# A change to a kernel

A Trainium2 kernel in raw Bass. Each change is traced through the code before it is run; then its result is given, and at the end why.

## The inputs

From the reference program:

~~~python
kernel_name = 'mk_prb_d1_jaxref_r8_3b02d2'
~~~

The reference program's inputs, by name, type and shape:

~~~text
L0_attn_hidden_states: float32 [2, 512, 512]
L0_attn_in_proj_w: float32 [18560, 512]
L0_attn_conv_w: float32 [10240, 1, 4]
L0_attn_conv_b: float32 [10240]
L0_attn_dt_bias: float32 [128]
L0_attn_A_log: float32 [128]
L0_attn_D: float32 [128]
L0_attn_norm_weight: float32 [8192]
L0_attn_out_proj_w: float32 [512, 8192]
L0_ffn_W: float32 [512, 512]
L0_ffn_b: float32 [512]
L0_ffn_A: float32 [8, 512, 16]
L0_ffn_B: float32 [8, 16, 512]
L0_ffn_p_scores: float32 [8]
~~~

## The kernel

This version passes the check below. Parts that the changes do not touch are left out, as marked.

~~~python
from contextlib import ExitStack
import concourse.bass as bass
from concourse import mybir
F32 = mybir.dt.float32
F32R = mybir.dt.float32r
BF16 = mybir.dt.bfloat16
ALU = mybir.AluOpType
ACT = mybir.ActivationFunctionType
AX_X = mybir.AxisListType.X
P = 128
BATCH = 2
SEQ = 512
T = BATCH * SEQ
HID = 512
KT = HID // P
HEADS = 128
HD = 64
NS = 128
G = 8
INTER = HEADS * HD
TAPS = 4
CH = 128
NC = SEQ // CH
TC = T // CH
TILES = INTER // P
RG = 8
KG = TILES // RG
# ... lines 28 to 34 left out
PAR_B, PAR_C = TILES, TILES + G
W_BIAS, W_D = TAPS, TAPS + 1
CREDIT = 2
def mm3(pe, out, a_hi, a_lo, b_hi, b_lo, first, last):
    pe.matmul(out, a_hi, b_hi, start=first, stop=False)
    pe.matmul(out, a_hi, b_lo, start=False, stop=False)
    return pe.matmul(out, a_lo, b_hi, start=False, stop=last)
def layer_kernel(nc, x, w_pairs, w_dt, params, dt_bias, a_log, norm_w, w_out,
# ... lines 43 to 46 left out
    with ExitStack() as top:
        sems = ExitStack()
        top.enter_context(sems)
        def sem(name):
            return sems.enter_context(nc.semaphore(name))
        def alloc(stack):
            def sb(name, shape, dt=F32):
                return stack.enter_context(nc.sbuf_tensor(name, shape, dt))
# ... lines 55 to 57 left out
        ffn_stored, pieces_stored = sem("ffn_stored"), sem("pieces_stored")
        gated_stored = [sem(f"gated_stored{b}") for b in range(BATCH)]
        sb, _ = alloc(top)
        x_hi = sb("x_hi", [P, KT, T], F32R)
        x_lo = sb("x_lo", [P, KT, T], F32R)
        cb = sb("cb", [P, BATCH, G, NC, CH])
        yg = sb("yg", [P, BATCH, SEQ])
        nw = sb("nw", [P, TILES])
        nw_now = sb("nw_now", [P, 2, KG])
# ... lines 67 to 72 stand in the diff
        s4 = {n: sem("b4_" + n) for n in ("hi", "sq", "lo", "red", "sum_full", "ms", "root", "rs", "out_full", "added",
                                          "o_hi", "o_lo", "nw")}
        o_loaded = [sem(f"o_loaded{half}") for half in range(BATCH)]
        nw_loaded, first_loaded = sem("nw_loaded"), sem("first_loaded")
        LEND = 16
        def at4(n):
            return n + (1 + LEND)
# ... lines 80 to 82 left out
        with ExitStack() as front:
            sb, _ = alloc(front)
            ident = sb("ident", [P, P])
            tri = sb("tri", [P, P])
            par = sb("par", [P, TILES + 2 * G, 8])
# ... lines 88 to 97 left out
            bank = pb("bank", [P, 8, SEQ])
            proj_bank = bank[:, 0:2]
# ... lines 100 to 112 left out
            def project(pe, bank, slot, z, b):
                toks = slice(b * SEQ, (b + 1) * SEQ)
                for k in range(KT):
                    last = mm3(pe, bank, w_hi[:, slot, z, k], w_lo[:, slot, z, k],
                               x_hi[:, k, toks], x_lo[:, k, toks], k == 0, k == KT - 1)
                return last
            with ExitStack() as one:
# ... lines 120 to 127 left out
                after = sb("after", [P, P])
                ones = sb("ones", [P, P])
                wd = sb("wd", [P, KT, HEADS])
                wd_hi = sb("wd_hi", [P, KT, HEADS], F32R)
                wd_lo = sb("wd_lo", [P, KT, HEADS], F32R)
# ... lines 133 to 136 left out
                fa_hi = sb("fa_hi", [P, KT, EXPERTS * RANK], F32R)
                fa_lo = sb("fa_lo", [P, KT, EXPERTS * RANK], F32R)
                fb = sb("fb", [EXPERTS * RANK, HID])
                fp = sb("fp", [EXPERTS * RANK, 1])
                bias = sb("bias", [P, HID])
                ut = sb("ut", [P, T])
                junk = sb("junk", [P, HID])
# ... lines 144 to 150 stand in the diff
                x_loaded = [sem(f"x_loaded{i}") for i in range(4)]
                dtw_loaded, ffn_loaded = sem("dtw_loaded"), sem("ffn_loaded")
                masks = sem("masks")
# ... lines 154 to 159 stand in the diff
                dve1, mag_done, dt_done, a_done = sem("dve1"), sem("mag_done"), sem("dt_done"), sem("a_done")
                cst_full, cs_full, dec_full, whole_full = sem("cst_full"), sem("cs_full"), sem("dec_full"), sem("whole_full")
                decays, pieces_done, zx_done = sem("decays"), sem("pieces_done"), sem("zx_done")
# ... lines 163 to 165 left out
                def _(sp):
                    xv = x.rearrange("(c p) d -> p c d", p=P)
# ... lines 168 to 174 stand in the diff
                    sp.dma_start(fb[:], f_bm).then_inc(ffn_loaded, 16)
                    sp.dma_start(fp[:], f_p).then_inc(ffn_loaded, 16)
                    sp.dma_start(bias[:], f_b.partition_broadcast(P)).then_inc(ffn_loaded, 16)
                    sp.dma_start(par[:], params).then_inc(ffn_loaded, 16)
                    load_pair(sp, 0)
                    load_pair(sp, 1)
                    for c in range(TC):
                        sp.wait_ge(ffn_ready, c + 1)
                        sp.dma_start(ffn_dram[c * CH:(c + 1) * CH], m_sb[:, c]).then_inc(ffn_stored, 16)
# ... lines 184 to 217 left out
                def _(act):
# ... lines 219 to 226 left out
                    act.wait_ge(dtw_loaded, 48)
                    act.activation(wd_hi[:], wd[:], ACT.Copy).then_inc(hi1, 1)
# ... lines 229 to 232 left out
                    act.activation(fw_hi[:], fw[:], ACT.Copy).then_inc(hi1, 1)
                    act.activation(fa_hi[:], fa[:], ACT.Copy).then_inc(hi1, 1)
# ... lines 235 to 240 stand in the diff
                    act.wait_ge(mag_done, 1)
                    act.activation(mag, mag, ACT.Exp, scale=-1.0).then_inc(mag_done, 1)
                    for i in range(2):
                        act.wait_ge(u_full, i + 1)
                        act.activation(ut[:, bass.ts(i, SEQ)], bank[:, 2 + i], ACT.Copy, scale=fp[:]).then_inc(u_ready, 1)
                    for c in range(TC):
                        act.wait_ge(m_full, c + 1)
                        act.activation(m_sb[:, c], bank[:, 6 + c % 2], ACT.Copy).then_inc(m_done, 1)
# ... lines 249 to 267 left out
                def _(dve):
# ... lines 269 to 278 left out
                    def normalize(half):
# ... lines 280 to 292 left out
                        link(dve.scalar_tensor_tensor(ln[:, 2, four], ln[:, 3, four], 1.5, ln[:, 2, four], ALU.add, ALU.mult))
# ... lines 294 to 297 left out
                    normalize(1)
                    x_low(1)
# ... lines 300 to 310 stand in the diff
                    link(dve.reciprocal(sq, ratio))
                    z_out(0)
# ... lines 313 to 340 left out
                    for c in range(TC):
                        dve.wait_ge(zx_done, c + 1)
                        dve.scalar_tensor_tensor(m_sb[:, c], m_sb[:, c], gam[:, 0, c:c + 1], xt[:, c],
                                                 ALU.mult, ALU.add).then_inc(ffn_ready, 1)
                @block.tensor
                def _(pe):
                    pe.wait_ge(masks, 7)
                    for i in range(8):
                        k, half = i % KT, i // KT
                        pe.wait_ge(xn_ready, 4 * half + 4)
                        for c in range(4):
# ... lines 352 to 364 stand in the diff
                        for k in range(KT):
# ... lines 366 to 371 stand in the diff
                            pe.wait_ge(z_done, c - 1)
                            pe.wait_ge(m_done, c - 1)
                        for k in range(KT):
                            last = mm3(pe, bank[:, 4 + c % 2], x_hi[:, k, tok], x_lo[:, k, tok], fw_hi[:, k], fw_lo[:, k],
                                       k == 0, k == KT - 1)
                        last.then_inc(z_full, 1)
                        pe.wait_ge(u_ready, 1 + c // NC)
                        pe.matmul(bank[:, 6 + c % 2], ut[:, tok], fb[:], start=True, stop=True).then_inc(m_full, 1)
                    pe.wait_ge(dt_done, 1)
                    for c in range(TC):
                        last = pe.matmul(bank[:, c // NC, bass.ts(c % NC, HEADS)], after[:], dtr[:, c], start=True, stop=True)
                    last.then_inc(dec_full, 1)
                    pe.wait_ge(u_ready, 2)
                    for b in range(BATCH):
                        last = pe.matmul(bank[:, 2 + b], ones[:], dtr[:, NC * b:NC * (b + 1)], start=True, stop=True)
                    last.then_inc(whole_full, 1)
                    pe.wait_ge(z_done, TC)
                    for c in range(TC):
                        last = pe.matmul(bank[:, 4 + c // NC, bass.ts(c % NC, CH)], dtr[:, c], tri[:], start=True, stop=True)
                    last.then_inc(cst_full, 1)
                    pe.wait_ge(m_done, TC)
                    for c in range(TC):
                        last = pe.matmul(bank[:, 6 + c // NC, bass.ts(c % NC, HEADS)], tri[:], dtr[:, c], start=True, stop=True)
                    last.then_inc(cs_full, 1)
                    pe.wait_ge(ring["lo"], 1)
                    for f in range(4):
                        pe.wait_ge(decays, f + 1)
                        project(pe, bank[:, f], 0, f // 2, f % 2).then_inc(filled2, 1)
                bb.close()
# ... lines 401 to 411 stand in the diff
                sp.dma_start(seg_l[6:9, slot], rows.rearrange("h j n -> j h n")).then_inc(seg_loaded[slot], 16)
            def tap_first(act, dst, bank, now, done):
                act.activation(dst, bank, ACT.Identity, scale=now[:, TAPS - 1:TAPS],
                               bias=now[:, W_BIAS:W_BIAS + 1]).then_inc(done, 1)
            def taps_rest(dve, dst, bank, now, taps, before):
                for back in range(1, TAPS):
                    if back > 1:
                        dve.wait_ge(taps, before + back - 1)
# ... lines 420 to 425 stand in the diff
                par_now = sb("par_now2", [P, 2, 2, 8])
                fill_bank = [bank[:, f] for f in range(4)]
                turn_bank, cb_bank = bank[:, 4:6], bank[:, 6:8]
                tap0, taps, act_done = sem("tap0_2"), sem("taps2"), sem("silu2")
                turned, turned_read, cb_full, cb_read, c_kept, par_ready = sem("turned2"), sem("turned2_read"), sem("cb_full"), sem("cb_read"), sem("c_kept"), sem("par_ready2")
                bb = ExitStack()
                block = bb.enter_context(nc.Block())
                def rounds(eng, one_group):
                    with eng.Fori(0, G // 2 - 1) as r:
                        for k in range(2):
                            one_group(r * 2 + k, k)
                    for k in range(2):
                        one_group(G - 2 + k, k)
# ... lines 439 to 446 left out
                def _(pe):
# ... lines 448 to 455 left out
                    def products(g, k):
# ... lines 457 to 459 left out
                        for b in range(BATCH):
                            for c in range(NC - 1):
                                last = pe.transpose(turn_bank[:, b, bass.ts(c, CH)], bc[:, k, 1, bass.ts(NC * b + c, CH)], ident[:])
                            last.then_inc(turned, 1)
                        if not isinstance(g, int) or g >= 1:
                            pe.wait_ge(cb_read, g)
                        for c in range(TC):
                            last = pe.matmul(cb_bank[:, c // NC, bass.ts(c % NC, CH)], bc[:, k, 1, bass.ts(c, CH)],
                                             bc[:, k, 0, bass.ts(c, CH)], start=True, stop=True)
                        last.then_inc(cb_full, 1)
                    def one(g, k):
# ... lines 471 to 476 stand in the diff
                        one(r * 2 + 2, 0)
                    pe.wait_ge(ring["lo"], G + 1)
                    for b in range(BATCH):
# ... lines 480 to 485 stand in the diff
                        for f in range(4):
                            z, b = f // 2, f % 2
                            dst = bc[:, k, z, bass.ts(b, SEQ)]
                            act.wait_ge(filled2, g * 4 + f + 1)
                            if f == 0 and (not isinstance(g, int) or g >= 2):
                                act.wait_ge(cb_full, g - 1)
                                act.wait_ge(c_kept, g - 1)
                            if f == 0:
                                act.wait_ge(par_ready, g * 2 + 2)
                            tap_first(act, dst, fill_bank[f], par_now[:, k, z], tap0)
                            if f == 0:
                                if not isinstance(g, int) or g >= 1:
                                    split_hi(act, g + 1, 1 - k)
# ... lines 499 to 501 left out
                    def silu(g, k, f):
# ... lines 503 to 508 stand in the diff
                        convs(r * 2 + 2, 0)
# ... lines 510 to 515 stand in the diff
                        for f in range(4):
                            z, b = f // 2, f % 2
                            dve.wait_ge(tap0, g * 4 + f + 1)
                            taps_rest(dve, bc[:, k, z, bass.ts(b, SEQ)], fill_bank[f], par_now[:, k, z], taps,
                                      (g * 4 + f) * (TAPS - 1))
                    def keep(g, k):
                        for b in range(BATCH):
                            dve.wait_ge(turned, g * 2 + b + 1)
                            dve.tensor_scalar(b_tok[:, b, :, bass.ds(g, 1), :].rearrange("p c g n -> p c (g n)"),
                                              turn_bank[:, b, 0:(NC - 1) * CH].rearrange("p (c n) -> p c n", n=NS),
                                              1.0, None, ALU.mult).then_inc(turned_read, 1)
                        dve.wait_ge(cb_full, g + 1)
                        dve.tensor_tensor(cb[:, :, bass.ds(g, 1)].rearrange("p b g c l -> p b (g c) l"),
                                          cb_bank[:].rearrange("p b (c l) -> p b c l", l=CH),
                                          tri[:].rearrange("p (b c l) -> p b c l", b=1, c=1).to_broadcast([P, BATCH, NC, CH]),
                                          ALU.mult).then_inc(cb_read, 1)
# ... lines 532 to 537 stand in the diff
                    dve.wait_ge(pieces_stored, 16)
                    keep(0, 0)
# ... lines 540 to 545 stand in the diff
                    def take(g, k):
                        for z in range(2):
                            pool.tensor_copy(par_now[:, k, z], par[:, bass.ds((PAR_B if z else PAR_C) + g, 1)].rearrange("p a w -> p (a w)")).then_inc(par_ready, 1)
                    take(0, 0)
                    take(1, 1)
                    def one(g, k):
                        split_lo(pool, g + 2, k)
                        if not isinstance(g, int) or g + 2 < G:
                            pool.wait_ge(taps, (g * 4 + 4) * (TAPS - 1))
                            take(g + 2, k)
                        pool.wait_ge(act_done, g * 4 + 2)
# ... lines 557 to 584 stand in the diff
                            tile(r * BODY + q, q, True, True)
# ... lines 586 to 588 left out
                head = lambda a, t: a[:, :, bass.ds(t * 2, 2)].rearrange("p c (h o) -> p c h o", o=1)
# ... lines 590 to 593 left out
                def _(sp):
# ... lines 595 to 597 left out
                    def tile(t, q, more, more2):
# ... lines 599 to 606 left out
                        for half in range(BATCH):
                            if isinstance(t, int) and t == TILES - BODY + HALF:
                                sp.dma_start(o_half[half], w_out[0, :, half * HALF:(half + 1) * HALF]).then_inc(o_loaded[half], 16)
                            if more and not more2:
                                sp.dma_start(g_first[half], gated_dram[0:KG, :, bass.ts(half, CH)].rearrange("k p n -> p k n")).then_inc(first_loaded, 16)
# ... lines 612 to 618 stand in the diff
                                pe.wait_ge(ring["lo"], t + (G + 1))
                            if z == 0:
                                pe.wait_ge(s["gate_ready"], at("gate_ready", t * 2 + (b - 2)))
                            else:
                                pe.wait_ge(s["taps"], at("taps", t * 2 + b))
                        toks = slice(b * SEQ, (b + 1) * SEQ)
                        for k in ks:
                            last = mm3(pe, proj_bank[:, b], w_hi[:, slot, z, k], w_lo[:, slot, z, k],
                                       x_hi[:, k, toks], x_lo[:, k, toks], k == 0, k == KT - 1)
                        if ks[-1] == KT - 1:
                            last.then_inc(s["filled"] if z == 0 else gate_filled, 1)
                    def turn_hs(t, q, b):
# ... lines 631 to 633 left out
                        for c in range(NC):
                            last = pe.transpose(turn_bank[:, c], hs[:, q % 2, b, bass.ts(c, CH)], ident[:])
                        last.then_inc(s["hs_turned"], 1)
                    def segs(t, q, b):
# ... lines 638 to 641 left out
                        for c in range(NC):
                            last = pe.matmul(seg_bank[:, c], seg_s[:, q % 2, bass.ts(NC * b + c, CH)],
                                             seg_l[:, q % 2, :, bass.ts(NC * b + c, CH)], start=True, stop=True)
                        last.then_inc(s["seg_full"], 1)
                    def states(t, q, b):
# ... lines 647 to 649 left out
                        for c in range(NC - 1):
                            last = pe.matmul(state_bank[:, c], b_tok[:, b, c, q], xw[:, b, c], start=True, stop=True)
                        last.then_inc(s["states_full"], 1)
                    def diag(t, q, b):
# ... lines 654 to 657 left out
                        for c in range(NC):
                            for h in range(2):
                                last = pe.matmul(diag_bank[bass.ts(h, HD), c], xd[:, b, c, bass.ts(h, HD)],
                                                 em[:, b, h, c], start=True, stop=True)
                        last.then_inc(s["diag_full"], 1)
                    def off(t, q, b):
                        u = t * 2 + b
                        pe.wait_ge(s["prev_steps"], at("prev_steps", u))
                        pe.wait_ge(s["y_added"], at("y_added", u - 1))
                        for c in range(NC - 1):
                            last = pe.matmul(off_bank[:, c], c_ch[:, q, b, c], prev[:, b, c], start=True, stop=True)
                        last.then_inc(s["off_full"], 1)
                    def turn_y(t, q, b):
                        u = t * 2 + b
                        pe.wait_ge(s["y_ready"], at("y_ready", u))
                        for c in range(NC - 1):
# ... lines 674 to 681 stand in the diff
                        turn_hs(t, q, 1)
# ... lines 683 to 690 left out
                    def tile(t, q, more, more2):
# ... lines 692 to 707 left out
                        fill(t + 1, slot, 1, 1, range(2))
                        off(t, q, 1)
                        fill(t + 1, slot, 1, 1, range(2, KT))
                        turn_y(t, q, 1)
# ... lines 712 to 722 stand in the diff
                        act.wait_ge(s["diag_full"], at("diag_full", u - 2))
                        act.activation(seg_bank[:], seg_bank[:], ACT.Abs).then_inc(s["abs_done"], 1)
                        act.wait_ge(s["abs_done"], at("abs_done", u))
                        act.activation(em[:, b].rearrange("p h c l -> p c h l"), seg_bank[:], ACT.Exp, scale=-1.0).then_inc(s["exp_done"], 1)
                    def first_state(t, b):
                        u = t * 2 + b
# ... lines 729 to 744 stand in the diff
                        if more:
# ... lines 746 to 749 left out
                        if more2:
                            act.wait_ge(gate_filled, t * 2 + 2)
# ... lines 752 to 762 stand in the diff
                        u = t * 2 + 2 + b
# ... lines 764 to 770 stand in the diff
                        act.activation(gate[:, nxt, b], proj_bank[:, b], ACT.Silu).then_inc(s["gate_ready"], 1)
                    rounds(act, tile)
                    lend4(act, "o_hi")
                    act.wait_ge(s4["nw"], at4(0))
                    for half in range(BATCH):
                        act.wait_ge(o_loaded[half], 16)
                    act.wait_ge(gate_filled, 2 * TILES)
                    for i in range(KG):
# ... lines 779 to 789 stand in the diff
                        dve.wait_ge(s["diag_full"], at("diag_full", u - 2))
                        dve.wait_ge(s["xw_ready"], at("xw_ready", u - 2))
                        dve.tensor_tensor(by_head(xd[:, b]), by_head(turn_bank[:]),
                                          head(dt[:, NC * b:NC * (b + 1)], t).to_broadcast([P, NC, 2, HD]),
                                          ALU.mult).then_inc(s["xd_ready"], 1)
                    def mix(t, q, b):
                        u = t * 2 + b
                        dve.wait_ge(s["exp_done"], at("exp_done", u))
# ... lines 798 to 811 left out
                    def join(t, b):
                        u = t * 2 + b
                        dve.wait_ge(s["off_full"], at("off_full", u))
                        dve.wait_ge(s["y_turned"], at("y_turned", u - 2))
                        dve.tensor_tensor(by_head(y[:, b]), by_head(off_bank[:, 0:NC - 1]),
                                          head(from_start[:, b], t).to_broadcast([P, NC - 1, 2, HD]),
                                          ALU.mult).then_inc(s["y_ready"], 1)
                    def skip(t, q, b):
                        u = t * 2 + b
# ... lines 821 to 827 stand in the diff
                        u = t * 2 + b
                        dve.wait_ge(s["y_turned"], at("y_turned", u))
                        dve.wait_ge(s["skip_added"], at("skip_added", u))
                        dve.tensor_tensor(yg[:, b, CH:], yg[:, b, CH:], off_bank[:, 0:NC - 1].rearrange("p c l -> p (c l)"),
                                          ALU.add).then_inc(s["y_added"], 1)
                    def lows(tiles):
                        for i in tiles:
                            dve.wait_ge(s4["o_hi"], at4(i))
                            dve.scalar_tensor_tensor(o_lo0[:, i], o_raw[i], nw_now[:, 0, i:i + 1],
                                                     o_hi0[:, i].bitcast(F32), ALU.mult, ALU.subtract).then_inc(s4["o_lo"], 1)
# ... lines 838 to 845 stand in the diff
                        scale_hs(t, 1)
# ... lines 847 to 851 left out
                        lows(range(0, 1))
                        add(t, 0)
                        skip(t, q, 1)
                        lows(range(1, 2))
# ... lines 856 to 874 stand in the diff
                        join(t, 1)
                        add(t, 1)
                    rounds(dve, tile)
                @block.gpsimd
                def _(pool):
                    lend(pool, "xw_ready", "gated")
                    def decay(t, b):
                        u = t * 2 + b
                        pool.wait_ge(s["xd_ready"], at("xd_ready", u))
                        pool.wait_ge(s["states_full"], at("states_full", u - 2))
# ... lines 885 to 887 left out
                    def gating(t, q, b):
                        u = t * 2 + b
# ... lines 890 to 902 stand in the diff
                            split_lo(pool, t + (G + 2), q % 2)
# ... lines 904 to 907 left out
        with ExitStack() as four:
# ... lines 909 to 917 left out
            o_lo = [o_lo0, sb("o_lo1", [P, KG, HID], F32R)]
# ... lines 919 to 1006 left out
            def _(dve):
# ... lines 1008 to 1030 left out
                def weights_lo(j, k, i):
                    dve.wait_ge(s4["o_hi"], at4(j * KG + i))
                    dve.scalar_tensor_tensor(o_lo[k][:, i], o_raw[i], nw_now[:, k, i:i + 1],
                                             o_hi[k][:, i].bitcast(F32), ALU.mult, ALU.subtract).then_inc(s4["o_lo"], 1)
                def take(j, k):
                    dve.tensor_scalar(nw_now[:, k], nw[:, bass.ds(j * KG, KG)], 1.0, None, ALU.mult).then_inc(s4["nw"], 1)
                def group(j, k):
                    if not isinstance(j, int) or j + 1 < RG:
                        take(j + 1, 1 - k)
                    for c in range(TC):
                        n = j * TC + c
                        dve.wait_ge(s4["hi"], at4(n))
                        dve.tensor_tensor(g_lo[:, c % GB], chunk(n, c),
                                          g_hi[:, c % GB].bitcast(F32), ALU.subtract).then_inc(s4["lo"], 1)
# ... lines 1045 to 1050 stand in the diff
                            finish(n - 2, (c - 2) % TC)
                        if not isinstance(j, int) or j + 1 < RG:
                            for i in duty(j, c):
                                weights_lo(j + 1, 1 - k, i)
# ... lines 1055 to 1058 left out
            @block.tensor
            def _(pe):
# ... lines 1061 to 1067 stand in the diff
                        pe.wait_ge(s4["added"], at4(n - OB))
                        for i in range(KG):
                            if i == KG // 2:
# ... lines 1071 to 1076 stand in the diff
                groups(pe, group)
            bb.close()
def kernel(L0_attn_hidden_states, L0_attn_in_proj_w, L0_attn_conv_w, L0_attn_conv_b, L0_attn_dt_bias, L0_attn_A_log,
           L0_attn_D, L0_attn_norm_weight, L0_attn_out_proj_w, L0_ffn_W, L0_ffn_b, L0_ffn_A, L0_ffn_B, L0_ffn_p_scores):
    import numpy as np
# ... lines 1082 to 1086 left out
    def paired(a, width):
        return a.reshape(RG, 2, G, width, -1).transpose(0, 2, 1, 3, 4).reshape(a.shape)
# ... lines 1089 to 1100 left out
    table[:INTER] = paired(table[:INTER], HD)
    params = table.reshape(-1, P, 8).transpose(1, 0, 2)
    norm_w = paired(np.asarray(L0_attn_norm_weight), HD).reshape(TILES, P).T
    w_out = paired(np.asarray(L0_attn_out_proj_w).T, HD).reshape(RG, KG, P, HID).transpose(0, 2, 1, 3)
    arrays = {
        "x": x,
# ... lines 1107 to 1113 stand in the diff
        "f_w": np.asarray(L0_ffn_W).reshape(HID, KT, P).transpose(2, 1, 0),
        "f_b": np.asarray(L0_ffn_b),
        "f_a": np.asarray(L0_ffn_A).transpose(1, 0, 2).reshape(KT, P, EXPERTS * RANK).transpose(1, 0, 2),
        "f_bm": np.asarray(L0_ffn_B).reshape(EXPERTS * RANK, HID),
        "f_p": np.repeat(np.asarray(L0_ffn_p_scores), RANK).reshape(EXPERTS * RANK, 1),
# ... lines 1119 to 1126 left out
~~~

## The check

Each version is built for the chip and then run in the instruction-level simulator with its race detector on. The run must end, and the outputs must be finite and agree with the reference within bounds. A version can fail by a data race, a semaphore race, a deadlock, NaN or inf, wrong values, a read of memory that it has not written, or a refusal by the build. The simulator fills memory that was never written with NaN and refuses most reads of bytes that still belong to an earlier tile.

## Change 1, to the kernel above

~~~diff
--- before.py
+++ after.py
@@ -67,6 +67,7 @@
         HALF = KG // BATCH
         o_half = [cb[:, b, 0:HALF].rearrange("p g c l -> p g (c l)") for b in range(BATCH)]
         o_raw = [o_half[i // HALF][:, i % HALF] for i in range(KG)]
+        LATE = KG // 2 + 1
         g_first = [cb[:, b, HALF:HALF + 2].rearrange("p g c l -> p (g c) l") for b in range(BATCH)]
         o_hi0 = x_hi[:].rearrange("p k t -> p (k t)").rearrange("p (i n) -> p i n", n=HID)
         o_lo0 = x_lo[:].rearrange("p k t -> p (k t)").rearrange("p (i n) -> p i n", n=HID)
@@ -144,7 +145,7 @@
                 norms = sb("norms", [P, 2, TC])
                 norm_r = sb("norm_r", [P, 2, TC])
                 gam = sb("gam", [P, 2, TC])
-                dtb = sb("dtb", [P, HEADS])
+                dtb = sb("dtb", [HEADS, 1])
                 alg = sb("alg", [P, HEADS])
                 dtr = sb("dtr", [P, TC, HEADS])
                 mag, ratio, sq, ser = [xn[:, 2 * i:2 * i + 2].rearrange("p a (c h) -> p (a c) h", h=HEADS) for i in range(4)]
@@ -154,6 +155,8 @@
                 st, ln_ready, ln_root = sem("st"), sem("ln_ready"), sem("ln_root")
                 xn_ready, xt_full, xh_done, xl_done = sem("xn_ready"), sem("x_turned"), sem("xh_done"), sem("xl_done")
                 hi1, lo1 = sem("hi1"), sem("lo1")
+                dtb_added, dt_turned = sem("dtb_added"), sem("dt_turned")
+                dt_by_head = dt[:].rearrange("p c h -> p (c h)")
                 dt_full, u_full, u_ready, z_full, m_full = sem("dt_full"), sem("u_full"), sem("u_ready"), sem("z_full"), sem("m_full")
                 z_done, zsq, msq, m_done = sem("z_done"), sem("zsq"), sem("msq"), sem("m_done")
                 roots, ffn_ready = sem("roots"), sem("ffn_ready")
@@ -168,7 +171,7 @@
                     for i in range(4):
                         sp.dma_start(xt[:, 2 * i:2 * i + 2], xv[:, 2 * i:2 * i + 2]).then_inc(x_loaded[i], 16)
                     sp.dma_start(wd[:], w_dt).then_inc(dtw_loaded, 16)
-                    sp.dma_start(dtb[:], dt_bias.partition_broadcast(P)).then_inc(dtw_loaded, 16)
+                    sp.dma_start(dtb[:], dt_bias).then_inc(dtw_loaded, 16)
                     sp.dma_start(alg[:], a_log.partition_broadcast(P)).then_inc(dtw_loaded, 16)
                     sp.dma_start(fw[:], f_w).then_inc(ffn_loaded, 16)
                     sp.dma_start(fa[:], f_a).then_inc(ffn_loaded, 16)
@@ -235,6 +238,9 @@
                     x_high(range(4, 8))
                     for w in range(2):
                         split_hi(act, w, w)
+                    for b in range(BATCH):
+                        act.wait_ge(dt_full, b + 1)
+                        act.activation(dt_by_head[:, bass.ts(b, SEQ)], bank[:, b], ACT.Identity, bias=dtb[:]).then_inc(dtb_added, 1)
                     act.activation(alg[:], alg[:], ACT.Exp).then_inc(a_done, 1)
                     act.wait_ge(dve1, 1)
                     act.activation(mag, dtr[:], ACT.Abs).then_inc(mag_done, 1)
@@ -300,11 +306,9 @@
                     def z_out(c):
                         dve.wait_ge(z_full, c + 1)
                         dve.tensor_tensor(z_sb[:, c], bank[:, 4 + c % 2], bias[:], ALU.add).then_inc(z_done, 1)
-                    dve.wait_ge(dt_full, 1)
-                    dve.wait_ge(dtw_loaded, 48)
+                    dve.wait_ge(dt_turned, 1)
                     every = lambda a: a[:].rearrange("p (c h) -> p c h", c=1).to_broadcast([P, TC, HEADS])
-                    dve.tensor_tensor(dtr[:], bank[:, 0:2].rearrange("p b (c h) -> p (b c) h", h=HEADS),
-                                      every(dtb), ALU.add).then_inc(dve1, 1)
+                    dve.tensor_copy(dtr[:], bank[:, 0:2].rearrange("p b (c h) -> p (b c) h", h=HEADS)).then_inc(dve1, 1)
                     dve.wait_ge(dve1, 1)
                     dve.wait_ge(mag_done, 2)
                     link(dve.tensor_scalar(ratio, mag, 2.0, None, ALU.add))
@@ -352,13 +356,13 @@
                             last = pe.transpose(bank[:, i, bass.ts(c, CH)], xn[:, 4 * half + c, bass.ts(k, P)], ident[:])
                         last.then_inc(xt_full, 1)
                     pe.wait_ge(lo1, 1)
-                    for c in range(TC):
-                        tok = bass.ts(c, CH)
-                        pe.wait_ge(xl_done, 4 if c < NC else 8)
+                    for b in range(BATCH):
+                        toks = bass.ts(b, SEQ)
+                        pe.wait_ge(xl_done, KT * (b + 1))
                         for k in range(KT):
-                            last = mm3(pe, bank[:, c // NC, bass.ts(c % NC, HEADS)], x_hi[:, k, tok], x_lo[:, k, tok],
-                                       wd_hi[:, k], wd_lo[:, k], k == 0, k == KT - 1)
-                    last.then_inc(dt_full, 1)
+                            last = mm3(pe, bank[:, b], wd_hi[:, k], wd_lo[:, k], x_hi[:, k, toks], x_lo[:, k, toks],
+                                       k == 0, k == KT - 1)
+                        last.then_inc(dt_full, 1)
                     pe.wait_ge(lo1, 3)
                     for i in range(2):
                         tok = bass.ts(i, SEQ)
@@ -366,6 +370,10 @@
                             last = mm3(pe, bank[:, 2 + i], fa_hi[:, k], fa_lo[:, k], x_hi[:, k, tok], x_lo[:, k, tok],
                                        k == 0, k == KT - 1)
                         last.then_inc(u_full, 1)
+                    pe.wait_ge(dtb_added, 2)
+                    for c in range(TC):
+                        last = pe.transpose(bank[:, c // NC, bass.ts(c % NC, HEADS)], dt_by_head[:, bass.ts(c, CH)], ident[:])
+                    last.then_inc(dt_turned, 1)
                     for c in range(TC):
                         tok = bass.ts(c, CH)
                         if c >= 2:
@@ -401,11 +409,22 @@
             sb, _ = alloc(front)
             b_tok = sb("b_tok", [P, BATCH, NC - 1, G, NS])
             c_ch = sb("c_ch", [P, G, BATCH, NC - 1, CH])
+            hs = sb("hs", [P, 2, BATCH, SEQ])
+            gate = sb("gate", [P, 2, BATCH, SEQ])
+            PAR = 4
+            par_tile = sb("par_tile", [P, PAR, 8])
             names = ("tap0", "taps", "hs_ready", "gate_ready", "filled", "hs_turned", "xd_ready", "xw_ready",
                      "seg_full", "abs_done", "exp_done", "m_ready", "states_full", "prev0", "prev_steps", "diag_full",
                      "off_full", "y_ready", "y_turned", "skip_added", "y_added", "gated")
             s = {n: sem("b3_" + n) for n in names}
             seg_loaded = [sem(f"seg_loaded{i}") for i in range(2)]
+            gate_filled, par_ready = sem("b3_gate_filled"), sem("par_ready3")
+            STEPS = {"taps": TAPS - 1, "prev_steps": 4}
+            def at(name, u):
+                return (u + (1 + CREDIT)) * STEPS.get(name, 1)
+            def lend(eng, *owned):
+                for n in owned:
+                    eng.sem_inc(s[n], CREDIT * STEPS.get(n, 1))
             def segments(sp, t, slot):
                 rows = pieces_dram[bass.ds(t * 2, 2)]
                 sp.dma_start(seg_s[0:6, slot], rows.rearrange("h j n -> (h j) n")).then_inc(seg_loaded[slot], 16)
@@ -420,6 +439,16 @@
                     dve.scalar_tensor_tensor(dst[:, back:], bank[:, 0:SEQ - back],
                                              now[:, TAPS - 1 - back:TAPS - back], dst[:, back:],
                                              ALU.mult, ALU.add).then_inc(taps, 1)
+            def conv(dve, t, q, b):
+                u = t * 2 + b
+                dve.wait_ge(s["tap0"], at("tap0", u))
+                taps_rest(dve, hs[:, q % 2, b], proj_bank[:, b], par_tile[:, q % PAR], s["taps"], at("taps", u - 1))
+            def silu_hs(act, t, par_t, b):
+                u = t * 2 + b
+                act.wait_ge(s["taps"], at("taps", u))
+                act.activation(hs[:, par_t, b], hs[:, par_t, b], ACT.Silu).then_inc(s["hs_ready"], 1)
+            def take_tile(pool, t, q):
+                pool.tensor_copy(par_tile[:, q % PAR], par[:, bass.ds(t, 1)].rearrange("p a w -> p (a w)")).then_inc(par_ready, 1)
             with ExitStack() as two:
                 sb, _ = alloc(two)
                 bc = sb("bc", [P, 2, 2, T])
@@ -471,6 +500,7 @@
                         if not isinstance(g, int) or g < G - 1:
                             fills(g + 1, 1 - k)
                         products(g, k)
+                    lend(pe, "filled")
                     one(0, 0)
                     with pe.Fori(0, G // 2 - 1) as r:
                         one(r * 2 + 1, 1)
@@ -480,6 +510,9 @@
                         pe.wait_ge(taps, ((G - 1) * 4 + b + 1) * (TAPS - 1))
                         project(pe, proj_bank[:, b], G % 2, 0, b).then_inc(s["filled"], 1)
                     one(G - 1, 1)
+                    for b in range(BATCH):
+                        pe.wait_ge(s["taps"], at("taps", b))
+                        project(pe, proj_bank[:, b], G % 2, 1, b).then_inc(gate_filled, 1)
                 @block.scalar
                 def _(act):
                     def convs(g, k):
@@ -503,6 +536,7 @@
                         dst = bc[:, k, f // 2, bass.ts(f % 2, SEQ)]
                         act.wait_ge(taps, (g * 4 + f + 1) * (TAPS - 1))
                         act.activation(dst, dst, ACT.Silu).then_inc(act_done, 1)
+                    lend(act, "tap0", "hs_ready", "gate_ready")
                     convs(0, 0)
                     with act.Fori(0, G // 2 - 1) as r:
                         convs(r * 2 + 1, 1)
@@ -510,6 +544,15 @@
                     convs(G - 1, 1)
                     act.wait_ge(filled2, G * 4)
                     split_hi(act, G + 1, (G + 1) % 2)
+                    for b in range(BATCH):
+                        act.wait_ge(s["filled"], at("filled", b))
+                        act.wait_ge(par_ready, 1)
+                        tap_first(act, hs[:, 0, b], proj_bank[:, b], par_tile[:, 0], s["tap0"])
+                    for b in range(BATCH):
+                        silu_hs(act, 0, 0, b)
+                    for b in range(BATCH):
+                        act.wait_ge(gate_filled, b + 1)
+                        act.activation(gate[:, 0, b], proj_bank[:, b], ACT.Silu).then_inc(s["gate_ready"], 1)
                 @block.vector
                 def _(dve):
                     def one(g, k):
@@ -532,6 +575,7 @@
                     def both(g, k):
                         one(g + 1, 1 - k)
                         keep(g, k)
+                    lend(dve, "taps")
                     one(0, 0)
                     one(1, 1)
                     dve.wait_ge(ffn_stored, 16 * TC)
@@ -540,6 +584,8 @@
                     with dve.Fori(0, G // 2 - 1) as r:
                         both(r * 2 + 1, 1)
                         both(r * 2 + 2, 0)
+                    for b in range(BATCH):
+                        conv(dve, 0, 0, b)
                     keep(G - 1, 1)
                 @block.gpsimd
                 def _(pool):
@@ -557,28 +603,19 @@
                         pool.tensor_copy(c_ch[:, bass.ds(g, 1)].rearrange("p g b c l -> p (g b) (c l)"),
                                          bc[:, k, 0].rearrange("p (b t) -> p b t", b=BATCH)[:, :, CH:]).then_inc(c_kept, 1)
                     rounds(pool, one)
+                    take_tile(pool, 0, 0)
+                    take_tile(pool, 1, 1)
                 bb.close()
             with ExitStack() as three:
-                PAR = 4
                 sb, _ = alloc(three)
-                hs = sb("hs", [P, 2, BATCH, SEQ])
-                gate = sb("gate", [P, 2, BATCH, SEQ])
                 xd = sb("xd", [P, BATCH, NC, P])
                 xw = sb("xw", [P, BATCH, NC - 1, P])
                 em = sb("em", [P, BATCH, 2, NC, CH])
                 y = sb("y", [P, BATCH, NC - 1, P])
                 prev = sb("prev", [P, BATCH, NC - 1, P])
                 warm = sb("warm", [P, 1])
-                par_now = sb("par_now3", [P, PAR, 8])
                 seg_bank = bank[:, 2:4].rearrange("p a (c h l) -> p (a c) h l", h=2, l=CH)
                 turn_bank, diag_bank, off_bank, state_bank = [bank[:, i].rearrange("p (c l) -> p c l", l=CH) for i in range(4, 8)]
-                gate_filled, par_ready = sem("b3_gate_filled"), sem("par_ready3")
-                STEPS = {"taps": TAPS - 1, "prev_steps": 4}
-                def at(name, u):
-                    return (u + (1 + CREDIT)) * STEPS.get(name, 1)
-                def lend(eng, *owned):
-                    for n in owned:
-                        eng.sem_inc(s[n], CREDIT * STEPS.get(n, 1))
                 def rounds(eng, tile):
                     with eng.Fori(0, ROUNDS - 1) as r:
                         for q in range(BODY):
@@ -612,7 +649,7 @@
                     rounds(sp, tile)
                 @block.tensor
                 def _(pe):
-                    lend(pe, "filled", "hs_turned", "seg_full", "states_full", "diag_full", "off_full", "y_turned")
+                    lend(pe, "hs_turned", "seg_full", "states_full", "diag_full", "off_full", "y_turned")
                     def fill(t, slot, z, b, ks=range(KT)):
                         if ks[0] == 0:
                             if z == 0 and b == 0:
@@ -674,8 +711,6 @@
                             last = pe.transpose(off_bank[:, c], y[:, b, c], ident[:])
                         last.then_inc(s["y_turned"], 1)
                     segs(0, 0, 0)
-                    for b in range(BATCH):
-                        fill(0, 0, 1, b)
                     def last_tile(t, q):
                         turn_hs(t, q, 0)
                         segs(t, q, 1)
@@ -712,11 +747,7 @@
                     rounds(pe, tile)
                 @block.scalar
                 def _(act):
-                    lend(act, "tap0", "hs_ready", "gate_ready", "abs_done", "exp_done", "prev0")
-                    def silu_hs(t, par_t, b):
-                        u = t * 2 + b
-                        act.wait_ge(s["taps"], at("taps", u))
-                        act.activation(hs[:, par_t, b], hs[:, par_t, b], ACT.Silu).then_inc(s["hs_ready"], 1)
+                    lend(act, "abs_done", "exp_done", "prev0")
                     def exps(t, b):
                         u = t * 2 + b
                         act.wait_ge(s["seg_full"], at("seg_full", u))
@@ -729,16 +760,7 @@
                         act.wait_ge(s["states_full"], at("states_full", u))
                         act.wait_ge(s["off_full"], at("off_full", u - 2))
                         act.activation(prev[:, b, 0], state_bank[:, 0], ACT.Copy).then_inc(s["prev0"], 1)
-                    for b in range(BATCH):
-                        act.wait_ge(s["filled"], at("filled", b))
-                        act.wait_ge(par_ready, 1)
-                        tap_first(act, hs[:, 0, b], proj_bank[:, b], par_now[:, 0], s["tap0"])
                     exps(0, 0)
-                    for b in range(BATCH):
-                        silu_hs(0, 0, b)
-                    for b in range(BATCH):
-                        act.wait_ge(gate_filled, b + 1)
-                        act.activation(gate[:, 0, b], proj_bank[:, b], ACT.Silu).then_inc(s["gate_ready"], 1)
                     def tile(t, q, more, more2):
                         nxt = (q + 1) % 2
                         exps(t, 1)
@@ -752,11 +774,11 @@
                             split_hi(act, t + (G + 2), q % 2)
                         if more:
                             tap_next(t, q, 1)
-                            silu_hs(t + 1, nxt, 0)
+                            silu_hs(act, t + 1, nxt, 0)
                             silu_gate_next(t, nxt, 0)
                         first_state(t, 1)
                         if more:
-                            silu_hs(t + 1, nxt, 1)
+                            silu_hs(act, t + 1, nxt, 1)
                             silu_gate_next(t, nxt, 1)
                             act.activation(warm[:], ident[:, 0:1], ACT.Exp)
                     def tap_next(t, q, b):
@@ -764,7 +786,7 @@
                         act.wait_ge(s["filled"], at("filled", u))
                         act.wait_ge(s["skip_added"], at("skip_added", t * 2 - 2 + b))
                         act.wait_ge(par_ready, t + 2)
-                        tap_first(act, hs[:, (q + 1) % 2, b], proj_bank[:, b], par_now[:, (q + 1) % PAR], s["tap0"])
+                        tap_first(act, hs[:, (q + 1) % 2, b], proj_bank[:, b], par_tile[:, (q + 1) % PAR], s["tap0"])
                     def silu_gate_next(t, nxt, b):
                         act.wait_ge(gate_filled, t * 2 + (3 + b))
                         act.wait_ge(s["gated"], at("gated", t * 2 - 2 + b))
@@ -779,11 +801,7 @@
                         act.activation(o_hi0[:, i], o_raw[i], ACT.Copy, scale=nw_now[:, 0, i:i + 1]).then_inc(s4["o_hi"], 1)
                 @block.vector
                 def _(dve):
-                    lend(dve, "taps", "xd_ready", "m_ready", "prev_steps", "y_ready", "skip_added", "y_added")
-                    def conv(t, q, b):
-                        u = t * 2 + b
-                        dve.wait_ge(s["tap0"], at("tap0", u))
-                        taps_rest(dve, hs[:, q % 2, b], proj_bank[:, b], par_now[:, q % PAR], s["taps"], at("taps", u - 1))
+                    lend(dve, "xd_ready", "m_ready", "prev_steps", "y_ready", "skip_added", "y_added")
                     def scale_hs(t, b):
                         u = t * 2 + b
                         dve.wait_ge(s["hs_turned"], at("hs_turned", u))
@@ -821,7 +839,7 @@
                         dve.wait_ge(s["diag_full"], at("diag_full", u))
                         dve.wait_ge(gated_stored[b], (t + 1) * 16)
                         dve.scalar_tensor_tensor(yg[:, b], hs[:, q % 2, b],
-                                                 par_now[:, q % PAR, W_D:W_D + 1],
+                                                 par_tile[:, q % PAR, W_D:W_D + 1],
                                                  diag_bank[:].rearrange("p c l -> p (c l)"),
                                                  ALU.mult, ALU.add).then_inc(s["skip_added"], 1)
                     def add(t, b):
@@ -838,8 +856,6 @@
                     lend4(dve, "o_lo", "nw")
                     dve.wait_ge(nw_loaded, 16)
                     dve.tensor_scalar(nw_now[:, 0], nw[:, 0:KG], 1.0, None, ALU.mult).then_inc(s4["nw"], 1)
-                    for b in range(BATCH):
-                        conv(0, 0, b)
                     mix(0, 0, 0)
                     def last_tile(t, q):
                         scale_hs(t, 0)
@@ -856,19 +872,19 @@
                         join(t, 1)
                         lows(range(2, 3))
                         add(t, 1)
-                        lows(range(3, KG))
+                        lows(range(3, LATE))
                     def tile(t, q, more, more2):
                         if not more:
                             return last_tile(t, q)
                         scale_hs(t, 0)
                         mix(t, q, 1)
                         carry(t, 0)
-                        conv(t + 1, q + 1, 0)
+                        conv(dve, t + 1, q + 1, 0)
                         scale_hs(t, 1)
                         mix(t + 1, (q + 1) % BODY, 0)
                         join(t, 0)
                         skip(t, q, 0)
-                        conv(t + 1, q + 1, 1)
+                        conv(dve, t + 1, q + 1, 1)
                         add(t, 0)
                         carry(t, 1)
                         skip(t, q, 1)
@@ -890,13 +906,9 @@
                         pool.wait_ge(s["y_added"], at("y_added", u))
                         pool.wait_ge(s["gate_ready"], at("gate_ready", u))
                         pool.tensor_tensor(yg[:, b], yg[:, b], gate[:, q % 2, b], ALU.mult).then_inc(s["gated"], 1)
-                    def take(t, q):
-                        pool.tensor_copy(par_now[:, q % PAR], par[:, bass.ds(t, 1)].rearrange("p a w -> p (a w)")).then_inc(par_ready, 1)
-                    take(0, 0)
-                    take(1, 1)
                     def tile(t, q, more, more2):
                         if more2:
-                            take(t + 2, q + 2)
+                            take_tile(pool, t + 2, q + 2)
                         decay(t, 0)
                         decay(t, 1)
                         if more2:
@@ -1045,6 +1057,9 @@
                         dve.wait_ge(s4["sq"], at4(n))
                         dve.wait_ge(s4["sum_full"], at4(n - 2))
                         dve.tensor_reduce(g_red[:, c % 2], g_sq[:, c % 2].rearrange("p k l -> p l k"), AX_X, ALU.add).then_inc(s4["red"], 1)
+                        if isinstance(n, int) and n == 0:
+                            for i in range(LATE, KG):
+                                weights_lo(0, 0, i)
                         if not isinstance(n, int) or n >= 1:
                             mean(n - 1, (c - 1) % TC)
                         if not isinstance(n, int) or n >= 2:
@@ -1061,7 +1076,8 @@
                 lend4(pe, "sum_full", "out_full")
                 pe.wait_ge(ready4, 1)
                 def group(j, k):
-                    pe.wait_ge(s4["o_lo"], at4(j * KG + (KG - 1)))
+                    first = isinstance(j, int) and j == 0
+                    pe.wait_ge(s4["o_lo"], at4(LATE - 1 if first else j * KG + (KG - 1)))
                     for c in range(TC):
                         n = j * TC + c
                         pe.wait_ge(s4["lo"], at4(n))
@@ -1071,6 +1087,8 @@
                                 pe.wait_ge(s4["red"], at4(n))
                                 pe.wait_ge(s4["ms"], at4(n - 2))
                                 pe.matmul(sum_bank[:, c % 2, 0:2], g_red[:, c % 2], one_col[:], start=True, stop=True).then_inc(s4["sum_full"], 1)
+                            if first and c == 0 and i >= LATE:
+                                pe.wait_ge(s4["o_lo"], at4(i))
                             last = mm3(pe, out_bank[:, c % OB], g_hi[:, c % GB, i], g_lo[:, c % GB, i],
                                        o_hi[k][:, i], o_lo[k][:, i], i == 0, i == KG - 1)
                         last.then_inc(s4["out_full"], 1)
@@ -1107,7 +1125,7 @@
         "w_pairs": pairs,
         "w_dt": w_dt,
         "params": params,
-        "dt_bias": paired(np.asarray(L0_attn_dt_bias), 1),
+        "dt_bias": paired(np.asarray(L0_attn_dt_bias), 1).reshape(HEADS, 1),
         "a_log": paired(np.asarray(L0_attn_A_log), 1),
         "norm_w": norm_w,
         "w_out": w_out,
~~~

### Trace

1. Hunks, in order.
- `LATE = KG // 2 + 1` = 5.
- `dtb` becomes `[HEADS, 1]`, and its DMA is no longer a broadcast. New sems `dtb_added`, `dt_turned`; view `dt_by_head` over `dt`.
- ACT adds the bias from banks 0, 1 into `dt`. DVE's add becomes a copy after `dt_turned`. PE's dt product swaps operands and gains eight transposes.
- `hs`, `gate`, `par_tile`, `gate_filled`, `par_ready`, `at`, `lend`, `conv`, `silu_hs`, `take_tile` move from stack `three` to just before stack `two`.
- Block two gains tile 0's gate fill (PE), taps and Silus (ACT), convs (DVE) and `take_tile` 0 and 1 (Pool). Block three loses them.
- Lends of "filled", "tap0", "hs_ready", "gate_ready", "taps" move to block two.
- `lows` stops at LATE; items 5 to 7 move to block four, with PE waits to match.
- `dt_bias` is reshaped on the host.

2. dt product. Stationary `wd_hi[:, k]` is [128, 128], moving `x_hi[:, k, toks]` is [128, 512], and the output is one 2 KiB bank of [heads, tokens]. Banks 0 and 1 wait for `xl_done` 4 and 8, the same values per bank as before. ACT waits `dt_full` b+1 and reads bank b while PE writes only other banks. A [128,1] pointer bias is legal, and the bytes are ordered by ACT's earlier `act.wait_ge(dtw_loaded, 48)`. PE transposes after `dtb_added` 2, so bank 0 and 1 reads are over. DVE reads after `dt_turned`. Values agree: transposing chunk c gives [tokens, heads].

3. Does this new chain deadlock? PE needs `lo1` 3 for the u products before it reaches `dtb_added`; ACT's adds need only `dt_full`; DVE then needs `dt_turned`. The producer of `lo1` is in left-out lines. ACT issues all the `hi1` splits earlier, so no cycle appears in print.

4. Space. Stack `two` now holds `bc` 16 KiB plus `hs` and `gate` 16 KiB. Stack `three` held those 16 KiB plus `xd` 4, `xw` 3, `em` 8, `y` 3, `prev` 3. Block two's sum stays below block three's. `bc` moves up by a little over 16 KiB; whether it now covers a buffer of `one` with a store in flight depends on left-out lines 120 to 127.

5. Lends. `at("filled", 0)` = 3 is 2 lent plus 1. `at("taps", -1)` = 6 is the 6 lent, and `at("taps", 0)` = 9, `at("taps", 1)` = 12. `at("tap0", 0)` = 3. Each owner lends on its own engine at the start of its block-two program. All reachable.

6. Block-two tail order. DVE runs `keep(6, 0)` inside the loop's last trip, then the two convs, then `keep(7, 1)`. PE's `products(7)` needs `cb_read` 7, already given by `keep(6)`. PE then waits `s["taps"]` 9 and 12, from the convs. The convs need `tap0`, from ACT after `convs(7)`. No cycle. The gate product into bank b follows the taps of that bank, so neither ACT nor DVE still reads it.

7. Who writes `par_tile[:, 0]` before ACT's first `tap_first` on `hs`? The writer is `take_tile(pool, 0, 0)`, with `.then_inc(par_ready, 1)`; the reader waits `act.wait_ge(par_ready, 1)`. Which semaphore does that name hold? Before stack `two`: `gate_filled, par_ready = sem("b3_gate_filled"), sem("par_ready3")`. Inside `two`, at the same function level (a `with`, not a `def`): `turned, turned_read, cb_full, cb_read, c_kept, par_ready = ... sem("par_ready2")`. The second assignment replaces the first. Formerly stack `three` reassigned the name after `two`; that line has gone. `take_tile` looks the name up when called, so it too increments `par_ready2`.

8. Counts on `par_ready2`. `take(g, k)` increments twice per group: 2 after `take(0, 0)`, 4 after `take(1, 1)`, 16 after group 7. `take_tile` 0 and 1 make 17 and 18. ACT's `convs(7)` already waited for g*2+2 = 16. A wait for 1 therefore returns at once and says nothing of `take_tile(0)`, whose increment is the 17th.

9. Does another wait give the order? ACT also waits `s["filled"]` at 3. PE's project for that waits `ring["lo"]` G+1 = 9 and `taps` 87 for b = 0; 9 is the split of pair 8, made in Pool's `one(6)`. The `take_tile` calls come after `rounds(pool, one)`, hence after Pool's `one(7)`: `split_lo(pool, 9, 1)`, `act_done` 30, then the `c_ch` copy. Nothing PE or ACT awaits lies at or after `take_tile`. There is no order.

10. Which comes first in time? By name, `split_lo` of pair 9 consumes what `split_hi(act, G + 1, ...)` makes (its body is left out), and ACT issues that just ahead of the `tap_first`. Pool must then do a split over a weight pair and a 768-element copy before `take_tile(0)`. The Trainium skill puts two-input GpSimd work at about 2.6 cycles per element, so this takes microseconds. PE's first project needs taps that finish before ACT's last Silus of group 7. ACT thus most likely reaches `tap_first` while Pool is still splitting. It reads `par_tile[:, 0]` as scale and bias with no write made under that name. The tile is newly allocated over addresses freed with stack `one`, or never used.

11. Is that read caught as a race or as a stale read? At the ACT read no Pool write to the tile has yet happened, so the first thing visible is bytes never written, or belonging to a tile of stack `one`. A race report would need the later Pool write.

12. Remaining places. Block three's `act.wait_ge(par_ready, t + 2)` is also satisfied by the 18 counts, so later tiles lose their guard too. Weight slot 0 is guarded: `act.wait_ge(gate_filled, t * 2 + 2)` precedes the split of pair 10. In block four, DVE makes items 5 to 7 at n = 0 after `red`, and PE's first group waits `at4(4)`, then `at4(i)` for i at or above 5. `sum_full` is issued at i = 4, before those waits, so no cycle appears. `o_raw` and `nw_now[:, 0]` must survive until then; `take(1, 1)` writes slot 1 only.

13. Weighing. The rebinding of `par_ready` removes the only order between Pool's `take_tile(0)` and ACT's read of `par_tile`. On the likely schedule the read precedes the write, so an unwritten or stale read is forecast first; a race report on the same bytes is the next possibility, and the unseen layout of stack `one` is a lesser risk.

Verdict before the run: it reads memory that it has not written, or goes out of bounds (chance of passing: 4 in 100).

### Result

The version read memory that it had not written, or went out of bounds.

~~~text
RuntimeError: Attempt to read data for sbuf tensor par_tile (id: 56) accessed memory that's potentially conflicting with
  - fw_lo (line 54, 
~~~

## Trying a fix

Steps 7 to 9 found this: `par_ready` is rebound to `par_ready2`, so `act.wait_ge(par_ready, 1)` does not order the read of `par_tile` (id 56) after `take_tile`. The bytes still count as `fw_lo`; line 54 is the allocator's `enter_context` line, not the faulty read.

~~~diff
--- before.py
+++ after.py
@@ -457,5 +457,5 @@
                 turn_bank, cb_bank = bank[:, 4:6], bank[:, 6:8]
                 tap0, taps, act_done = sem("tap0_2"), sem("taps2"), sem("silu2")
-                turned, turned_read, cb_full, cb_read, c_kept, par_ready = sem("turned2"), sem("turned2_read"), sem("cb_full"), sem("cb_read"), sem("c_kept"), sem("par_ready2")
+                turned, turned_read, cb_full, cb_read, c_kept, par_ready2 = sem("turned2"), sem("turned2_read"), sem("cb_full"), sem("cb_read"), sem("c_kept"), sem("par_ready2")
                 bb = ExitStack()
                 block = bb.enter_context(nc.Block())
@@ -525,5 +525,5 @@
                                 act.wait_ge(c_kept, g - 1)
                             if f == 0:
-                                act.wait_ge(par_ready, g * 2 + 2)
+                                act.wait_ge(par_ready2, g * 2 + 2)
                             tap_first(act, dst, fill_bank[f], par_now[:, k, z], tap0)
                             if f == 0:
@@ -592,5 +592,5 @@
                     def take(g, k):
                         for z in range(2):
-                            pool.tensor_copy(par_now[:, k, z], par[:, bass.ds((PAR_B if z else PAR_C) + g, 1)].rearrange("p a w -> p (a w)")).then_inc(par_ready, 1)
+                            pool.tensor_copy(par_now[:, k, z], par[:, bass.ds((PAR_B if z else PAR_C) + g, 1)].rearrange("p a w -> p (a w)")).then_inc(par_ready2, 1)
                     take(0, 0)
                     take(1, 1)
~~~

Group copies now count on `par_ready2` up to 16, and `take_tile` counts on `par_ready3` from zero, so waits for 1 and t + 2 name the intended copies. Pool needs only Silus and the split of pair 9, which ACT issues before its new wait, so no cycle appears. No space or semaphore is added. The main risks are left-out uses of the old name, the moved `bc` over a store in flight, and the late items of block four. Chance of passing: 80 in 100.

The patched version passed the check.

The pass confirms that separate names close the fault and that no second fault shows in the simulator; the patched version was not run on a chip. It cures: the waits for 1 and `t + 2` now count `take_tile` alone, and no part of the change is given up. The three edits were tested together. The forecast's "Pool needs only Silus and the split of pair 9" guesses at left-out lines, among them the body of `split_lo`.

## Why change 1 failed

The deciding rule is Python name binding, from the code: a `with` opens no scope, and a name called inside a function such as `take_tile` is looked up when it runs. In the original kernel stack `three` bound `par_ready` anew after `two`, and that binding protected these reads.

On a chip (not run) the same early wait lets ACT use stale scale and bias.

The trace in hindsight. The forecast was right, and by the true cause. Step 7 decided it; steps 8 and 9 gave the counts and the missing order.

Step 12 is too wide: "is also satisfied by the 18 counts" holds only for t up to 16. Beyond that the wait `t + 2` needs some block-three increments but is still 16 too low, so that wait no longer guards the tile. That later tiles lose all order is not shown: in the tile before, ACT's `first_state` waits for `states_full`, a product over `xw`, and Pool calls `decay` after `take_tile`; the lines that would settle this chain are left out. The patched version does not have that fault.

Step 4 puts `hs` and `gate` in stack `two`, but the code allocates them on `front`; its sum of what is live in block two stands. Step 4's doubt about `bc` and left-out lines, and step 3's about `lo1`, are settled by the pass of the patched version, in the simulator. Step 10's timing was an estimate; the message agrees with it, and with step 11's stale tile of stack `one`.

To carry over. When a definition, of a semaphore or of a tile, is moved earlier in one Python function, check whether a later assignment rebinds the same name before its users run. For a semaphore, recount every wait on the object that the name then holds.
